# A change to a kernel

A Trainium2 kernel in raw Bass. Each change is traced through the code before it is run; then its result is given, and at the end why.

## The inputs

From the reference program:

~~~python
kernel_name = 'mk_gps_d1_gnn_r8_f2d083'
~~~

The reference program's inputs, by name, type and shape:

~~~text
x: float32 [6250, 256]
src: int32 [100000]
dst: int32 [100000]
edge_type_4: int32 [100000]
L0_gnn_edge_emb: float32 [4, 256]
L0_gnn_Wq: float32 [256, 256]
L0_gnn_bq: float32 [256]
L0_gnn_Wk: float32 [256, 256]
L0_gnn_bk: float32 [256]
L0_gnn_Wv: float32 [256, 256]
L0_gnn_bv: float32 [256]
L0_gnn_Ws: float32 [256, 256]
L0_gnn_bs: float32 [256]
L0_mix_w_qkv: float32 [256, 768]
L0_mix_b_qkv: float32 [768]
L0_mix_norm_g: float32 [256]
L0_mix_norm_b: float32 [256]
L0_mix_w_fc1: float32 [256, 768]
L0_mix_b_fc1: float32 [768]
L0_mix_w_fc2: float32 [768, 256]
L0_mix_b_fc2: float32 [256]
L0_ffn_Wr: float32 [256, 8]
L0_ffn_br: float32 [8]
L0_ffn_W1: float32 [8, 256, 256]
L0_ffn_b1: float32 [8, 256]
L0_ffn_g1: float32 [8, 256]
L0_ffn_be1: float32 [8, 256]
L0_ffn_m1: float32 [8, 256]
L0_ffn_v1: float32 [8, 256]
L0_ffn_W2: float32 [8, 256, 256]
L0_ffn_b2: float32 [8, 256]
L0_ffn_g2: float32 [8, 256]
L0_ffn_be2: float32 [8, 256]
L0_ffn_m2: float32 [8, 256]
L0_ffn_v2: float32 [8, 256]
L0_ffn_Wo: float32 [8, 256, 256]
L0_ffn_bo: float32 [8, 256]
~~~

## The kernel

This version passes the check below. Parts that the changes do not touch are left out, as marked.

~~~python
from contextlib import ExitStack
import concourse.bass as bass
from concourse import mybir
ALU = mybir.AluOpType
ACT = mybir.ActivationFunctionType
AX_X = mybir.AxisListType.X
F32 = mybir.dt.float32
BF16 = mybir.dt.bfloat16
I32 = mybir.dt.int32
U32 = mybir.dt.uint32
P = 128
BIG_NEG = -1.0e30
FAR = 1 << 20
def ds(start, size):
    return bass.ds(start, size)
def gps_layer_kernel(nc, x, src, dst, etype, edge_emb, Wq, bq, Wk, bk, Wv, bv, Ws, bs,
                     w_qkv, b_qkv, norm_g, norm_b, w_fc1, b_fc1, w_fc2, b_fc2,
                     Wr, br, W1, b1, g1, be1, m1, v1, W2, b2, g2, be2, m2, v2, Wo, bo, out):
    N, D = x.shape
    E = src.shape[0]
    NTYPE = edge_emb.shape[0]
    H, C = 4, 64
    NW = -(-N // P)
    TAIL = N - (NW - 1) * P
    ET = -(-E // P)
    G = 8
    NS = -(-(ET + NW) // G) * G
    NB = -(-NS // P)
    NSP = NB * P
    NGR = NS // G
    AC = D + H
# ... lines 32 to 40 left out
    TG = 4
    NG = (NW - 1) // TG
    NM = MH // P
# ... lines 44 to 49 stand in the diff
    def reuse(g, ring):
        return g + (1 + CREDIT - ring)
    srcS = nc.dram_tensor("edges_src", [(ET + 1) * P], I32, kind="Internal").ap()
# ... lines 53 to 57 left out
    relD = nc.dram_tensor("rel_rows", [NSP, P], BF16, kind="Internal").ap()
# ... lines 59 to 63 left out
    with ExitStack() as ctx:
        def sb(name, shape, dt):
            return ctx.enter_context(nc.sbuf_tensor(name, shape, dt))
        sems = {}
        def sem(name):
            if name not in sems:
                sems[name] = ctx.enter_context(nc.semaphore(name))
            return sems[name]
        nodes = sb("nodes", [P, NW * AC], F32)
        rows = sb("rows", [P, 16 * NSP + 8], F32)
        alpha = sb("alpha", [P, NSP * H], F32)
        srcC = sb("srcC", [P, NSP], U32)
        relC = sb("relC", [P, NSP], F32)
        relR = sb("relR", [P, NSP], F32)
        absR = sb("absR", [P, NSP], F32)
        work = sb("work", [P, 9280], F32)
        wrow = sb("wrow", [1, NSP], U32)
# ... lines 81 to 89 left out
        iota_f = sb("iota_f", [P, P], F32)
# ... lines 91 to 99 left out
        ps = ctx.enter_context(nc.psum_tensor("ps", [P, 8 * 512], F32))
        def bank(i, a=0, b=512):
            return ps[:, 512 * i + a:512 * i + b]
# ... lines 103 to 150 left out
        tcol_u = tiny[:, 48:56].bitcast(U32)
# ... lines 152 to 156 left out
        kS = [work[:, 2048 + 256 * k:2048 + 256 * (k + 1)] for k in range(2)]
        vsS = [work[:, 2560 + 512 * k:2560 + 512 * (k + 1)] for k in range(2)]
        mkv = [work[:, 3584 + 512 * k:3584 + 512 * (k + 1)] for k in range(2)]
# ... lines 160 to 172 stand in the diff
        bwR = rows[:, 2 * RW:3 * RW]
        penR = rows[:, 3 * RW:4 * RW]
# ... lines 175 to 180 stand in the diff
        def slot_n(i):
            return nodes[:, i * NSP:(i + 1) * NSP]
        def cut(t, at, n):
# ... lines 184 to 187 left out
        m_s = [cut(rows, W4 * (4 + b), W4) for b in range(2)]
        m_x1 = cut(rows, W4 * 6, W4)
# ... lines 190 to 192 left out
        assert W4 * 9 + NM * TG * P <= 16 * NSP
# ... lines 194 to 229 left out
            def link(ins):
                state[0] += 1
                ins.then_inc(sem(name), 1)
                eng.wait_ge(sem(name), state[0])
# ... lines 234 to 236 left out
        def _(sp):
            sp.dma_start(o_this, dst[0:E - 1].rearrange("(a b) -> a b", b=OC)).then_inc(sem("order_in"), 16)
            sp.dma_start(o_next, dst[1:E].rearrange("(a b) -> a b", b=OC)).then_inc(sem("order_in"), 16)
            sp.dma_start(srcS[0:E].rearrange("(a b) -> a b", a=160), src.rearrange("(a b) -> a b", a=160)).then_inc(sem("edges"), 16)
            sp.dma_start(dstS[0:E].rearrange("(a b) -> a b", a=160), dst.rearrange("(a b) -> a b", a=160)).then_inc(sem("edges"), 16)
            sp.wait_ge(sem("pads_set"), 1)
            one = lambda t, a, b: t[a:b].rearrange("(a b) -> a b", a=1)
            sp.dma_start(one(srcS, E, (ET + 1) * P), iota8_i[0:1, 0:(ET + 1) * P - E]).then_inc(sem("edges"), 16)
            sp.dma_start(one(dstS, E, ET * P), iota8_i[0:1, 256:256 + ET * P - E]).then_inc(sem("edges"), 16)
            sp.dma_start(one(dstS, ET * P, (ET + 1) * P), iota8_i[0:1, 384:384 + P]).then_inc(sem("edges"), 16)
# ... lines 247 to 255 left out
            sp.dma_start(nodes[0:TAIL, (NW - 1) * D:NW * D], x[(NW - 1) * P:N, :]).then_inc(sem("x_in"), 16)
# ... lines 257 to 280 left out
            sp.dma_start(xnD.rearrange("(t p) d -> p t d", p=P), nodes[:, 0:NW * D].rearrange("p (t d) -> p t d", d=D)).then_inc(sem("xn_out"), 16)
            sp.wait_ge(sem("xn_out"), 16)
            sp.sem_inc(sem("xn_stored"), 1)
            sp.sem_inc(sem("stored"), CREDIT)
            def store(t, k):
                sp.wait_ge(sem("qk_sb"), done(t))
                sp.dma_start(kD[ds(t * P, P), :], kS[k]).then_inc(sem("proj_out"), 16)
                sp.wait_ge(sem("vs_sb"), done(t))
                sp.dma_start(vD[ds(t * P, P), :], vsS[k][:, 0:D]).then_inc(sem("proj_out"), 16)
                sp.dma_start(sD[ds(t * P, P), :], vsS[k][:, D:2 * D]).then_inc(sem("proj_out"), 16)
                sp.wait_ge(sem("proj_out"), t * 48 + 48)
                sp.sem_inc(sem("stored"), 1)
# ... lines 293 to 302 left out
            def rel_load(j, b):
                sp.wait_ge(sem("oh_made"), reuse(j, 2))
                sp.dma_start(relq[b], relD[ds(j * G, G), :].rearrange("(a g) e -> a (g e)", a=1).partition_broadcast(P)).then_inc(sem(f"relq_in{b}"), 16)
            def tiles(t, g, n):
                return t[ds(g * (TG * P), n * P), :].rearrange("(t p) d -> p t d", p=P)
            def mix_load(g, b, n):
                for t, o in ((xnD, m_xn[b]), (sD, m_s[b])):
# ... lines 310 to 313 left out
                    sp.dma_start(m_x[b][0:TAIL, 0:D], x[(NW - 1) * P:N, :]).then_inc(sem(f"mix_rows{b}"), 16)
            def mix_store(g, n):
                sp.wait_ge(sem("m_out"), done(g))
# ... lines 317 to 341 stand in the diff
            sp.dma_start(e_bo, bo).then_inc(sem("exp_in"), 16)
            sp.dma_start(e_wr, Wr.rearrange("(k p) n -> p k n", p=P)).then_inc(sem("exp_in"), 16)
            sp.dma_start(e_br, br.rearrange("(a n) -> a n", a=1).partition_broadcast(P)).then_inc(sem("exp_in"), 16)
            for l, ws in enumerate(((g1, b1, be1, m1, v1), (g2, b2, be2, m2, v2))):
                for i, w in enumerate(ws):
                    sp.dma_start(e_prow[l][16 * i:16 * (i + 1), :], w.rearrange("e (k p) -> (e k) p", p=P)).then_inc(sem("exp_in"), 16)
            def res_load(g, b, n):
                sp.dma_start(f_res[b][:, 0:n * D].rearrange("p (t d) -> p t d", d=D), tiles(resD, g, n)).then_inc(sem(f"res_in{b}"), 16)
            def out_store(g, b, n):
                sp.wait_ge(sem("y_made"), done(g * NE + (NE - 1)))
                if n == TG:
                    sp.dma_start(tiles(out, g, n), f_y[b].rearrange("p (t d) -> p t d", d=D)).then_inc(sem("out_sent"), 16)
                else:
                    sp.dma_start(out[(NW - 1) * P:N, :], f_y[b][0:TAIL, 0:D]).then_inc(sem("out_sent"), 16)
# ... lines 356 to 362 stand in the diff
                if later:
                    sp.wait_ge(sem("y_init"), done(g))
                    res_load(g + 2, b, later)
                out_store(g, b, n)
            with sp.Fori(0, NG // 2 - 1) as it:
                for b in range(2):
                    experts(it * 2 + b, b, TG, TG)
            experts(NG - 2, 0, TG, 1)
            experts(NG - 1, 1, TG, 0)
            experts(NG, 0, 1, 0)
            sp.wait_ge(sem("out_sent"), 16 * (NG + 1))
        @block.gpsimd
        def _(pool):
            pool.iota(iota_s, pattern=[[1, NSP]], base=0, channel_multiplier=0, allow_small_or_imprecise_dtypes=True).then_inc(sem("iotas"), 1)
            pool.iota(iota_f[:, :], pattern=[[1, P]], base=0, channel_multiplier=0, allow_small_or_imprecise_dtypes=True).then_inc(sem("iotas"), 1)
            pool.iota(iota_p[:, :], pattern=[[0, 1]], base=0, channel_multiplier=1, allow_small_or_imprecise_dtypes=True).then_inc(sem("iotas"), 1)
            pool.iota(icol[:, 0:NB], pattern=[[P, NB]], base=0, channel_multiplier=1, allow_small_or_imprecise_dtypes=True).then_inc(sem("iotas"), 1)
            pool.memset(ident[:, :], 0.0).then_inc(sem("ident"), 1)
            pool.wait_ge(sem("ident"), 1)
            pool.affine_select(out=ident[:, :], in_=ident[:, :], compare_op=ALU.not_equal, fill=1.0,
                               base=0, pattern=[[-1, P]], channel_multiplier=1).then_inc(sem("ident"), 1)
            pool.memset(ones[:, :], 1.0).then_inc(sem("iotas"), 1)
            pool.wait_ge(sem("edges"), 80)
            pool.iota(iota8_i, pattern=[[1, NK], [0, G]], base=0, channel_multiplier=0).then_inc(sem("iotas"), 1)
# ... lines 387 to 391 left out
            def moved(ins):
# ... lines 393 to 395 left out
                pool.sem_inc(sem("sort_seen"), 1)
# ... lines 397 to 418 left out
            _, unsorted = nc.values_load_multi_w_load_instructions(o_flag, engines=(pool.engine,), min_val=0, max_val=1)
            with pool.If(unsorted[0]):
# ... lines 421 to 454 left out
                with pool.Fori(0, ET) as t:
# ... lines 456 to 461 left out
                    for i, o in ((0, dstT), (1, srcT)):
                        moved(pool.indirect_dma_start(out=o.rearrange("(a b) -> a b", b=1), out_offset=offset(t_place_u), in_=t_col[:, i:i + 1], in_offset=None))
# ... lines 464 to 468 left out
            pool.sem_inc(sem("edges_sorted"), 1)
            pool.wait_ge(sem("steps"), 1)
            for b in range(NB):
                for t, o in ((srcS, sg_i), (dstS, dg_i)):
# ... lines 473 to 494 stand in the diff
            act.sem_inc(sem("a_in"), CREDIT)
            act.sem_inc(sem("r4T_sb"), CREDIT)
            act.sem_inc(sem("xT_sb"), CREDIT)
# ... lines 498 to 501 left out
            def front(t, k):
                act.wait_ge(sem("xT_ps"), reuse(t, 2))
                act.activation(xs[k], nodes[:, ds(t * D, D)], ACT.Copy)
                act.activation(r4s[k], r4[:, ds(t * NTYPE, NTYPE)], ACT.Copy).then_inc(sem("a_in"), 1)
                act.wait_ge(sem("r4T_ps"), done(t))
                act.activation(r4T[k], bank(k, 0, P)[0:NTYPE, :], ACT.Copy).then_inc(sem("r4T_sb"), 1)
                act.wait_ge(sem("xT_ps"), done(t))
                act.wait_ge(sem("gram_ps"), reuse(t, 2))
                act.activation(xT[k], bank(2 + k), ACT.Copy).then_inc(sem("xT_sb"), 1)
# ... lines 511 to 514 left out
            act.sem_inc(sem("m_T_sb"), CREDIT)
            act.sem_inc(sem("m_std"), CREDIT)
            act.sem_inc(sem("gelu"), CREDIT)
            act.wait_ge(sem("a_neg"), 1)
            for i in range(2):
                act.activation(a_sm[:, i * C:(i + 1) * C], a_sm[:, i * C:(i + 1) * C], ACT.Exp, bias=a_v[1][:, i:i + 1],
                               scale=1.0 / C ** 0.5, accum_out=a_v[2][:, i:i + 1]).then_inc(sem("a_exp"), 1)
            def mix(g, p, n):
                if p == 0:
                    act.wait_ge(sem("m_T_ps"), done(g))
                    for i in range(NF):
                        ins = act.activation(m_T[:, i * TG * P:i * TG * P + n * P], bank(4 + i, 0, n * P), ACT.Copy)
                    ins.then_inc(sem("m_T_sb"), 1)
                if p == 1:
                    act.wait_ge(sem("m_var"), done(g))
                    act.activation(m_rs[:, 0:n], m_rs[:, 0:n], ACT.Sqrt).then_inc(sem("m_std"), 1)
                if p in (4, 5):
                    for i in range(NM // 2):
                        m = NM // 2 * (p - 4) + i
                        act.wait_ge(sem("fc1_ps"), done(g * NM + m))
                        act.activation(m_gT[:, m * TG * P:m * TG * P + n * P], bank(4 + m % 2, 0, n * P), ACT.Gelu,
                                       bias=m_col[:, 2 * NF + m:2 * NF + m + 1]).then_inc(sem("gelu"), 1)
            def pass1(g, n):
                for p in range(PIECES):
                    mix(g, p, n)
            with act.Fori(0, NG // 2) as it:
                for b in range(2):
                    pass1(it * 2 + b, TG)
            pass1(NG, 1)
            act.wait_ge(sem("shifted"), 1)
# ... lines 545 to 556 stand in the diff
            for l in range(2):
                ins = act.activation(e_sc[l], e_sc[l], ACT.Sqrt)
            ins.then_inc(sem("e_std"), 1)
            def first_part(g, b, n, q):
# ... lines 561 to 563 left out
                if q == 2:
                    act.wait_ge(sem("f_T_ps"), done(g))
                    for i in range(NF):
                        ins = act.activation(f_T[b][:, i * TG * P:i * TG * P + n * P], bank(6 + i, 0, n * P), ACT.Copy)
# ... lines 568 to 571 left out
                if q == 5:
                    act.wait_ge(sem("f_wT_ps"), done(g))
                    act.activation(f_wT[:, 0:n * P], bank(6, 0, n * P)[0:NE, :], ACT.Copy).then_inc(sem("f_wT_sb"), 1)
            def layer(l, u, e, n):
                s_ps, s_sb, o = (("l1_ps", "h1_sb", f_h1), ("l2_ps", "h2_sb", f_h2))[l]
                for m in range(NF):
# ... lines 578 to 580 left out
                    if m == 0 and l == 1:
                        act.wait_ge(sem("l3_ps"), reuse(u, 2))
# ... lines 583 to 601 left out
        def _(pe):
            for s in ("r4T_ps", "es_ps", "xT_ps", "qk_ps", "vs_ps", "mkv_ps", "gram_ps", "hist_ps", "qg_ps", "agg_ps", "m_T_ps", "x1_ps", "m_hT_ps", "fc1_ps",
                      "fc2_ps", "f_T_ps", "lg_ps", "f_wT_ps", "bo_ps", "l1_ps", "l2_ps", "l3_ps"):
                pe.sem_inc(sem(s), CREDIT)
# ... lines 606 to 623 left out
            turn(relR, 0).then_inc(sem("rel_ps"), 1)
# ... lines 625 to 627 left out
            pe.matmul(bank(4, 0, NK), loh[0][:, 0:P], koh[0][:, 0:NK], start=False, stop=False, skip_group_check=True).then_inc(sem("hist_zero"), 1)
            with pe.Fori(0, HT // (2 * G)) as it:
                for b in range(2):
                    c = it * 2 + b
                    pe.wait_ge(sem("oneh"), done(c))
# ... lines 633 to 643 left out
            def front(t, k):
                pe.wait_ge(sem("a_in"), done(t))
                pe.wait_ge(sem("xp_made"), reuse(t, 2))
# ... lines 647 to 649 left out
                pe.wait_ge(sem("xp_made"), done(t))
                pe.wait_ge(sem("xT_sb"), reuse(t, 2))
# ... lines 652 to 654 left out
            def project(t, k, n):
                pe.wait_ge(sem("xT_sb"), done(t))
                for s_ps, s_sb, bk_, lhs, w in (("mkv_ps", "mkv_sb", 6, 0, w_mix[:, :, D:3 * D]),
                                                ("qk_ps", "qk_sb", 4, 2, w_gnn[:, :, 0:2 * D]),
                                                ("vs_ps", "vs_sb", 5, 2, w_gnn[:, :, 2 * D:4 * D])):
                    pe.wait_ge(sem(s_sb), reuse(t, 1))
# ... lines 661 to 663 left out
                pe.wait_ge(sem("mkv_sb"), done(t))
# ... lines 665 to 695 left out
            pe.wait_ge(sem("qk_sb"), done(NW - 1))
            pe.wait_ge(sem("vs_sb"), done(NW - 1))
            def mix(g, b, p, n):
                if p == 0:
                    pe.wait_ge(sem(f"mix_rows{b}"), (g - b) * 24 + 48)
                    pe.wait_ge(sem("gelu"), done(g * NM - 1))
                    for t in range(n):
                        for i in range(NF):
                            last = pe.transpose(bank(4 + i, t * P, (t + 1) * P), m_xn[b][:, t * D + i * P:t * D + (i + 1) * P], ident[:, :])
                    last.then_inc(sem("m_T_ps"), 1)
                if p == 1:
                    pe.wait_ge(sem("m_T_sb"), done(g))
                    pe.wait_ge(sem("m_out"), reuse(g, 1))
                    for t in range(n):
                        for i in range(NF):
                            last = pe.matmul(bank(6 + t // 2, t % 2 * D, (t % 2 + 1) * D), m_T[:, i * TG * P + t * P:i * TG * P + (t + 1) * P], w_qf[:, i, :], start=(i == 0), stop=(i == 1))
                    last.then_inc(sem("x1_ps"), 1)
                if p == 3:
                    pe.wait_ge(sem("m_z"), done(g))
                    for t in range(n):
                        for i in range(NF):
                            last = pe.transpose(bank(4 + i, t * P, (t + 1) * P), m_xn[b][:, t * D + i * P:t * D + (i + 1) * P], ident[:, :])
                    last.then_inc(sem("m_hT_ps"), 1)
                if p in (4, 5):
                    pe.wait_ge(sem("m_hT_sb"), done(g))
                    for k in range(NM // 2):
                        m = NM // 2 * (p - 4) + k
                        if m >= 2:
                            pe.wait_ge(sem("gelu"), done(g * NM + (m - 2)))
                        for i in range(NF):
                            last = pe.matmul(bank(4 + m % 2, 0, n * P), w_f1[:, i, m * P:(m + 1) * P], m_hT[:, i * TG * P:i * TG * P + n * P], start=(i == 0), stop=(i == 1))
                        last.then_inc(sem("fc1_ps"), 1)
                if p in (6, 7):
                    pe.wait_ge(sem("gelu"), done(g * NM + (NM - 1)))
                    last = None
                    for t in range(2 * (p - 6), min(n, 2 * (p - 6) + 2)):
                        for m in range(NM):
                            last = pe.matmul(bank(6 + t // 2, t % 2 * D, (t % 2 + 1) * D), m_gT[:, m * TG * P + t * P:m * TG * P + (t + 1) * P], w_f2[:, m, :], start=(m == 0), stop=(m == NM - 1))
                    if p == 7 and last is not None or n == 1 and p == 6:
                        last.then_inc(sem("fc2_ps"), 1)
            def edges(j, b):
                _, win = nc.values_load_multi_w_load_instructions(wrow[0:1, ds(j * G, G)], engines=(pe.engine,), min_val=0, max_val=NW - 1)
                pe.wait_ge(sem("oh_made"), done(j))
                for h in range(2):
                    pe.wait_ge(sem("prod_made"), reuse(j * 2 + h, 2))
                    for g in range(4):
                        s = 4 * h + g
                        last = pe.matmul(ps[:, 1024 * h + 256 * g:1024 * h + 256 * (g + 1)], oh[b][:, s * P:(s + 1) * P],
                                         nodes[:, ds(win[s] * D, D)], start=True, stop=True)
                    last.then_inc(sem("qg_ps"), 1)
# ... lines 746 to 757 stand in the diff
                for b in range(NB):
                    last = pe.transpose(ps[:, 1024 * h + b * P:1024 * h + (b + 1) * P], al[:, h, b * P:(b + 1) * P], ident[:, :])
                last.then_inc(sem("row_turn"), 1)
            pe.wait_ge(sem("ends_made"), 1)
            for i in range(4):
                for b in range(NB):
                    last = pe.transpose(ps[0:H, 1024 * i + b * P:1024 * i + (b + 1) * P], ends[i][:, b * H:(b + 1) * H], ident[:, :])
            last.then_inc(sem("ends_turn"), 1)
            pe.wait_ge(sem("carry_made"), 1)
            for i in range(2):
                for b in range(NB):
                    last = pe.transpose(bank(i, b * H, (b + 1) * H), carry[i][:, b * P:(b + 1) * P], ident[0:H, 0:H])
# ... lines 770 to 772 left out
            for h in range(H):
                for b in range(NB):
                    n = h * NB + b
# ... lines 776 to 790 stand in the diff
            last.then_inc(sem("par_turn"), 1)
            def first_part(g, b, n, q):
                if q == 2:
                    pe.wait_ge(sem("f_z_made"), done(g))
                    pe.wait_ge(sem("y_init"), reuse(g, 1))
# ... lines 796 to 815 left out
            def layer(l, u, e, b, n):
# ... lines 817 to 819 left out
                for m in range(NF):
                    pe.wait_ge(sem(s_sb), reuse(u * NF + m, 2))
# ... lines 822 to 824 left out
            def last_layer(u, e, n):
                pe.wait_ge(sem("h2_sb"), done(u * NF + (NF - 1)))
                pe.wait_ge(sem("y_made"), reuse(u, 1))
# ... lines 828 to 831 left out
            def experts(g, b, n, nxt):
                for e in range(NE):
# ... lines 834 to 836 left out
                    elif nxt:
                        layer(0, g * NE + (e + 1), 0, 1 - b, nxt)
                    last_layer(g * NE + e, e, n)
                    if nxt:
                        first_part(g + 1, 1 - b, nxt, e)
# ... lines 842 to 845 left out
            with pe.Fori(0, NG // 2 - 1) as it:
                for b in range(2):
                    experts(it * 2 + b, b, TG, TG)
            experts(NG - 2, 0, TG, TG)
            experts(NG - 1, 1, TG, 1)
# ... lines 851 to 857 stand in the diff
            def link(ins):
                link_n[0] += 1
                ins.then_inc(sem("link"), 1)
                dve.wait_ge(sem("link"), link_n[0])
# ... lines 862 to 864 left out
            dve.memset(nodes[:, (NW - 1) * D:NW * D], 0.0).then_inc(sem("x_pad_set"), 1)
# ... lines 866 to 870 left out
            dve.tensor_reduce(o_sum[0:OR, :], o_gt, AX_X, ALU.add).then_inc(sem("order_seen"), 1)
# ... lines 872 to 891 left out
            for h in range(2):
                dve.tensor_tensor(cmp[0:1, h * w2:(h + 1) * w2], iota_s[0:1, h * w2:(h + 1) * w2], bank(1 + h, 0, w2)[0:1, :], ALU.subtract).then_inc(sem("t_row"), 1)
            dve.wait_ge(sem("t_row"), 2)
            link(dve.tensor_scalar(wrow[:, :], cmp[0:1, :], float(NW - 1), None, ALU.min))
            dve.sem_inc(sem("tcol_sb"), 1)
# ... lines 897 to 901 left out
            dve.scalar_tensor_tensor(out=key_f, in0=key_f, scalar=float(NTYPE), in1=hy_i, op0=ALU.mult, op1=ALU.add).then_inc(sem("hist_rows"), 1)
# ... lines 903 to 911 left out
            dve.tensor_copy(keyC, ps[:, 6 * 512:6 * 512 + HT]).then_inc(sem("hist_cols"), 1)
# ... lines 913 to 915 left out
            dve.tensor_copy(srcC[:, :], ps[:, 1024:1024 + NSP]).then_inc(sem("srcC_made"), 1)
            dve.wait_ge(sem("srcC_made"), 1)
            dve.tensor_copy(relB, relR[:, :]).then_inc(sem("relB_made"), 1)
# ... lines 919 to 923 left out
            dve.sem_inc(sem("hist_z"), 1)
            dve.wait_ge(sem("hist_zero"), 1)
            with dve.Fori(0, HT // (2 * G)) as it:
                for b in range(2):
                    c = it * 2 + b
                    dve.wait_ge(sem("hist_ps"), reuse(c, 2))
# ... lines 930 to 932 left out
                    ins.then_inc(sem("oneh"), 1)
            dve.wait_ge(sem("x_in"), 80)
            with dve.Fori(0, NW) as t:
                dve.bn_stats(stats[:, ds(t * 6, 6)], nodes[:, ds(t * D, D)]).then_inc(sem("bn"), 1)
# ... lines 937 to 943 left out
            with dve.Fori(0, NW) as t:
                dve.tensor_scalar(nodes[:, ds(t * D, D)], nodes[:, ds(t * D, D)], mv[:, ds(t * 2, 1)], rstd[:, ds(t, 1)],
                                  ALU.subtract, ALU.mult).then_inc(sem("xn_made"), 1)
# ... lines 947 to 952 left out
            dve.tensor_tensor(r4v, r4v, count.unsqueeze(2).broadcast_to([P, NW, NTYPE]), ALU.mult).then_inc(sem("r4_made"), 1)
# ... lines 954 to 956 left out
            def front(t, k):
                dve.wait_ge(sem("es_ps"), done(t))
                dve.tensor_tensor(xp[k], bank(k, P, P + D), xs[k], ALU.add).then_inc(sem("xp_made"), 1)
            def evacuate(t, k):
                dve.wait_ge(sem("mkv_ps"), done(t))
                dve.wait_ge(sem("gram_ps"), reuse(t, 2))
                dve.tensor_tensor(mkv[k], bank(6), b_mix[:, D:3 * D], ALU.add).then_inc(sem("mkv_sb"), 1)
                dve.wait_ge(sem("qk_ps"), done(t))
                dve.tensor_tensor(nodes[:, ds(t * D, D)], bank(4, 0, D), b_gnn[:, 0:D], ALU.add)
                dve.wait_ge(sem("stored"), reuse(t, 2))
                dve.tensor_tensor(kS[k], bank(4, D, 2 * D), b_gnn[:, D:2 * D], ALU.add).then_inc(sem("qk_sb"), 1)
                dve.wait_ge(sem("vs_ps"), done(t))
                dve.tensor_tensor(vsS[k], bank(5), b_gnn[:, 2 * D:4 * D], ALU.add).then_inc(sem("vs_sb"), 1)
# ... lines 970 to 987 left out
            dve.tensor_scalar(a_v[1], a_v[0], -1.0 / C ** 0.5, None, ALU.mult).then_inc(sem("a_neg"), 1)
# ... lines 989 to 1006 left out
            dve.sem_inc(sem("att_used"), 1)
            def chained(name, base):
                state = [0]
                def add(ins):
                    state[0] += 1
                    ins.then_inc(sem(name), 1)
                    dve.wait_ge(sem(name), base + state[0])
# ... lines 1014 to 1020 stand in the diff
                    dve.wait_ge(sem("x1_ps"), done(g))
                    dve.wait_ge(sem("res_stored"), reuse(g, 1))
                    go(dve.tensor_tensor(m_x1[:, 0:n * D], ps[:, 6 * 512:6 * 512 + n * D], m_xn[b][:, 0:n * D], ALU.add))
                    go(dve.tensor_tensor(three(m_x1), three(m_x1), brow(0), ALU.add))
                    for t in range(n):
                        ins = dve.bn_stats(m_st[:, t * 6:(t + 1) * 6], m_x1[:, t * D:(t + 1) * D])
                    go(ins)
                    dve.memset(spare[:, 1:2], 0.0)
                    for t in range(n):
                        ins = dve.bn_aggr(m_mv[:, t * 2:(t + 1) * 2], m_st[:, t * 6:(t + 1) * 6])
                    go(ins)
                    dve.tensor_scalar(m_rs[:, 0:n], m_mv[:, 0:2 * n].rearrange("p (t c) -> p c t", c=2)[:, 1, :], EPS, None, ALU.add).then_inc(sem("m_var"), 1)
                if p == 2:
                    dve.wait_ge(sem("m_std"), done(g))
                    go(dve.reciprocal(m_rs[:, 0:n], m_rs[:, 0:n]))
                    for t in range(n):
                        ins = dve.tensor_scalar(m_xn[b][:, t * D:(t + 1) * D], m_x1[:, t * D:(t + 1) * D], m_mv[:, 2 * t:2 * t + 1], m_rs[:, t:t + 1], ALU.subtract, ALU.mult)
                    ins.then_inc(sem("m_z"), 1)
                    dve.wait_ge(sem(f"mix_rows{b}"), (g - b) * 24 + 48)
                    go(dve.tensor_tensor(m_s[b][:, 0:n * D], m_s[b][:, 0:n * D], m_x[b][:, 0:n * D], ALU.add))
                if p == 3:
                    dve.wait_ge(sem("m_hT_ps"), done(g))
                    for i in range(NF):
                        ins = dve.tensor_scalar(m_hT[:, i * TG * P:i * TG * P + n * P], bank(4 + i, 0, n * P), m_col[:, i:i + 1], m_col[:, NF + i:NF + i + 1], ALU.mult, ALU.add)
                    ins.then_inc(sem("m_hT_sb"), 1)
                if p == 4:
# ... lines 1047 to 1083 stand in the diff
            link(dve.scalar_tensor_tensor(out=slot_n(10), in0=relR[:, :], scalar=float(P - 1), in1=slot_n(10), op0=ALU.is_gt, op1=ALU.add))
            link(dve.tensor_scalar(slot_n(10), slot_n(10), BIG_NEG, None, ALU.mult))
            inv = slot_n(10)
            fresh = slot_n(11)
            ab = absR[:, :].rearrange("p (b e) -> p b e", b=NB)
# ... lines 1089 to 1091 left out
            link(dve.tensor_scalar(penR.rearrange("p (h x) -> p h x", h=H), fresh.unsqueeze(1).broadcast_to([P, H, NSP]), BIG_NEG, None, ALU.mult))
            link(dve.memset(rows[:, 4 * RW:4 * RW + 1], BIG_NEG))
            for h in range(H):
                dve.wait_ge(sem("row_turn"), h + 1)
                link(dve.scalar_tensor_tensor(out=atR[:, h * NSP:(h + 1) * NSP], in0=ps[:, 1024 * h:1024 * h + NSP], scalar=1.0 / C ** 0.5,
# ... lines 1097 to 1111 left out
            dve.tensor_copy(ev[3], ab[:, :, P - 1:P].broadcast_to([P, NB, H])).then_inc(sem("ends_made"), 1)
# ... lines 1113 to 1127 left out
            link(dve.tensor_scalar(cont, cont, -BIG_NEG, BIG_NEG, ALU.mult, ALU.add))
            dve.memset(carry[0], BIG_NEG)
            link(dve.memset(carry[1], BIG_NEG))
            dve.tensor_tensor(carry[0][:, 1:NSP], fsc[:, 0:Z], cont[:, 1:NSP], ALU.add)
            dve.tensor_tensor(carry[1][:, 0:Z], bsc[:, 1:NSP], cont[:, 1:NSP], ALU.add).then_inc(sem("carry_made"), 1)
            dve.wait_ge(sem("carry_turn"), 1)
            for i, e in ((0, 0), (1, P - 1)):
                link(dve.tensor_tensor(av[:, :, :, e], sv[i], bank(i, 0, NB * H).rearrange("p (b h) -> p b h", b=NB), ALU.max))
            dve.sem_inc(sem("carry_in"), 1)
            scans()
            link(dve.tensor_tensor(fwR, fwR, bwR, ALU.max))
            for i, e in ((0, 0), (1, P - 1)):
# ... lines 1140 to 1172 stand in the diff
                ins = dve.tensor_scalar(e_sc[l], e_par[l][:, 64:80], 0.001, None, ALU.add)
            ins.then_inc(sem("e_var"), 1)
            dve.wait_ge(sem("e_std"), 1)
            for l in range(2):
                pg, pb, pbe, pm = [e_par[l][:, 16 * i:16 * (i + 1)] for i in range(4)]
                link(dve.reciprocal(e_sc[l], e_sc[l]))
                link(dve.tensor_tensor(e_sc[l], e_sc[l], pg, ALU.mult))
                link(dve.tensor_tensor(e_sh[l], pb, pm, ALU.subtract))
                link(dve.tensor_tensor(e_sh[l], e_sh[l], e_sc[l], ALU.mult))
                link(dve.tensor_tensor(e_sh[l], e_sh[l], pbe, ALU.add))
            dve.sem_inc(sem("e_ready"), 1)
            def first_part(g, b, m, n, q, go):
# ... lines 1185 to 1187 left out
                if q == 0:
                    go(dve.tensor_scalar(f_rc[:, 0:n * H].rearrange("p (t h) -> p t h", h=H), av[:, :, D:AC], 1e-16, None, ALU.add))
                    go(dve.reciprocal(f_rc[:, 0:n * H], f_rc[:, 0:n * H]))
                    dve.wait_ge(sem("y_stored"), reuse(g, 2))
# ... lines 1192 to 1209 left out
                if q == 3:
# ... lines 1211 to 1213 left out
                    dve.tensor_tensor(l3, l3, f_m[:, 0:n].unsqueeze(2).broadcast_to([P, n, NE]), ALU.subtract).then_inc(sem("f_sub"), 1)
                if q == 4:
# ... lines 1216 to 1218 left out
                    dve.tensor_tensor(f_w[b][:, 0:n * NE].rearrange("p (t e) -> p t e", e=NE), l3, f_m[:, 0:n].unsqueeze(2).broadcast_to([P, n, NE]), ALU.mult).then_inc(sem("f_w_made"), 1)
                if q == 6:
                    dve.wait_ge(sem("bo_ps"), done(g))
                    dve.tensor_tensor(y[:, 0:n * D], ps[:, 6 * 512:6 * 512 + n * D], y[:, 0:n * D], ALU.add).then_inc(sem("y_init"), 1)
            def experts(g, b, m, n, nxt):
                go, state = chained("fchain", (g + 1) * 11)
# ... lines 1225 to 1236 left out
            go, _ = chained("fchain", 0)
# ... lines 1238 to 1269 left out
~~~

## The check

Each version is built for the chip and then run in the instruction-level simulator with its race detector on. The run must end, and the outputs must be finite and agree with the reference within bounds. A version can fail by a data race, a semaphore race, a deadlock, NaN or inf, wrong values, a read of memory that it has not written, or a refusal by the build. The simulator fills memory that was never written with NaN and refuses most reads of bytes that still belong to an earlier tile.

## Change 1, to the kernel above

~~~diff
--- before.py
+++ after.py
@@ -44,6 +44,9 @@
     NF = D // P
     PIECES = NGR // (NG + 1)
     assert NW == NG * TG + 1 and NG % 2 == 0 and PIECES * (NG + 1) == NGR and PIECES == 8 and NE == 8
+    HG = G // 2
+    NHF = 2 * NGR
+    KV = 4
     CREDIT = 2
     def done(g):
         return g + (1 + CREDIT)
@@ -160,13 +163,12 @@
         r4s = [work[:, 4608 + 4 * k:4608 + 4 * (k + 1)] for k in range(2)]
         r4T = [work[0:NTYPE, 4616 + 128 * k:4616 + 128 * (k + 1)] for k in range(2)]
         gramS = work[:, 4900:4900 + 256]
-        kv = [work[:, G * AC * b:G * AC * (b + 1)] for b in range(2)]
+        kv = [work[:, HG * AC * b:HG * AC * (b + 1)].rearrange("p (g a) -> p g a", a=AC) for b in range(KV)]
         oh = [work[:, 2 * G * AC + G * P * b:2 * G * AC + G * P * (b + 1)] for b in range(2)]
-        prod = work[:, 2 * G * AC + 2 * G * P:2 * G * AC + 2 * G * P + G * D]
-        relq = [work[:, 2 * G * AC + 2 * G * P + G * D + G * P // 2 * b:
-                     2 * G * AC + 2 * G * P + G * D + G * P // 2 * (b + 1)].bitcast(BF16) for b in range(2)]
+        relq = [work[:, 2 * G * AC + 2 * G * P + G * P // 2 * b:2 * G * AC + 2 * G * P + G * P // 2 * (b + 1)].bitcast(BF16) for b in range(2)]
+        ohh = [work[:, 2 * G * AC + HG * P * b:2 * G * AC + HG * P * (b + 1)] for b in range(4)]
         idx = [tiny[:, 128 + G * b:128 + G * (b + 1)].bitcast(U32) for b in range(2)]
-        assert 2 * G * AC + 2 * G * P + G * D + G * P <= 9280
+        assert 2 * G * AC + 3 * G * P <= 9280
         RW = H * NSP
         atR = rows[:, 0:RW]
         fwR = rows[:, RW:2 * RW]
@@ -175,6 +177,11 @@
         penN = rows[:, 3 * RW + 1:4 * RW + 1]
         ends = [ends_all[:, i * NB * H:(i + 1) * NB * H] for i in range(4)]
         saved = [ends_all[:, (4 + i) * NB * H:(5 + i) * NB * H] for i in range(2)]
+        base_w = absR[0:1, 0:NSP // HG].bitcast(U32)
+        base_f = absR[0:1, NSP // 2:NSP // 2 + NSP // HG]
+        slot_w = relR[0:1, :].bitcast(U32)
+        zeros = absR[:, NSP - AC // 2:NSP].bitcast(BF16)
+        assert NSP // 2 + NSP // HG <= NSP - AC // 2
         def line(i):
             return nodes[0:H, i * NSP:(i + 1) * NSP]
         carry = [line(8), line(9)]
@@ -317,25 +324,30 @@
                 sp.dma_start(tiles(resD, g, n), m_x1[:, 0:n * D].rearrange("p (t d) -> p t d", d=D)).then_inc(sem("res_out"), 16)
                 sp.wait_ge(sem("res_out"), g * 16 + 16)
                 sp.sem_inc(sem("res_stored"), 1)
-            def pass1(g, b, n, nxt):
+            def pass1(g, b, nxt, before):
                 for p in range(PIECES):
-                    rel_load(g * PIECES + p, p % 2)
-                    if p == 0 and nxt:
+                    if g is not NG or p < PIECES - 2:
+                        rel_load(g * PIECES + (p + 2), p % 2)
+                    if p == 0 and before:
+                        mix_store(g - 1, before)
+                    if p == 1 and nxt:
                         if nxt == 1:
                             sp.wait_ge(sem("m_x_zero"), 1)
                         sp.wait_ge(sem("m_out"), reuse(g + 1, 2))
                         mix_load(g + 1, 1 - b, nxt)
-                mix_store(g, n)
             sp.sem_inc(sem("res_stored"), CREDIT)
             sp.wait_ge(sem("rel_out"), 16)
             sp.wait_ge(sem("att_used"), 1)
+            rel_load(0, 0)
+            rel_load(1, 1)
             mix_load(0, 0, TG)
+            pass1(0, 0, TG, 0)
             with sp.Fori(0, NG // 2 - 1) as it:
                 for b in range(2):
-                    pass1(it * 2 + b, b, TG, TG)
-            pass1(NG - 2, 0, TG, TG)
-            pass1(NG - 1, 1, TG, 1)
-            pass1(NG, 0, 1, 0)
+                    pass1(it * 2 + (b + 1), 1 - b, TG, TG)
+            pass1(NG - 1, 1, 1, TG)
+            pass1(NG, 0, 0, TG)
+            mix_store(NG, 1)
             sp.wait_ge(sem("ex_cols"), 1)
             for i, w in enumerate((W1, W2, Wo)):
                 sp.dma_start(rows[:, NE * NF * D * i:NE * NF * D * (i + 1)].rearrange("p (e n) -> p e n", n=D), w.rearrange("e (k p) n -> p (e k) n", p=P)).then_inc(sem("exp_in"), 16)
@@ -356,7 +368,7 @@
                 sp.wait_ge(sem("out_sent"), g * 16 + 16)
                 sp.sem_inc(sem("y_stored"), 1)
             sp.sem_inc(sem("y_stored"), CREDIT)
-            sp.wait_ge(sem("acc_made"), done(NGR * G - 1))
+            sp.wait_ge(sem("acc_made"), done(NHF - 1))
             res_load(0, 0, TG)
             res_load(1, 1, TG)
             def experts(g, b, n, later):
@@ -473,22 +485,26 @@
                     pool.indirect_dma_start(out=o[:, b * P:(b + 1) * P], out_offset=None, in_=t.rearrange("(t e) -> t e", e=P),
                                             in_offset=bass.IndirectOffsetOnAxis(ap=tcol_u[:, b:b + 1], axis=0)).then_inc(sem("rows_in"), 16)
             def gather(j, b, m, table):
+                pool.wait_ge(sem("kv_used"), j * 2 + 1)
                 pool.tensor_copy(idx[b], srcC[:, ds(m * G, G)]).then_inc(sem("idx_made"), 1)
                 pool.wait_ge(sem("idx_made"), j + 1)
                 pool.sem_inc(sem("gathers_begun"), 1)
-                for g in range(G):
-                    pool.indirect_dma_start(out=kv[b][:, g * AC:g * AC + D], out_offset=None, in_=table,
-                                            in_offset=bass.IndirectOffsetOnAxis(ap=idx[b][:, g:g + 1], axis=0)).then_inc(sem(f"kv_in{b}"), 16)
+                for h in range(2):
+                    if h:
+                        pool.wait_ge(sem("kv_used"), j * 2 + (h + 1))
+                        pool.sem_inc(sem("gathers_begun"), 1)
+                    for g in range(HG):
+                        pool.indirect_dma_start(out=kv[2 * b + h][:, g, 0:D], out_offset=None, in_=table,
+                                                in_offset=bass.IndirectOffsetOnAxis(ap=idx[b][:, HG * h + g:HG * h + g + 1], axis=0)).then_inc(sem(f"kv_in{2 * b + h}"), 16)
+            pool.sem_inc(sem("kv_used"), KV)
             pool.wait_ge(sem("proj_out"), NW * 48)
             pool.wait_ge(sem("srcC_made"), 1)
             pool.wait_ge(sem("att_used"), 1)
             with pool.Fori(0, NGR // 2) as it:
                 for b in range(2):
-                    pool.wait_ge(sem("kv_used"), reuse(it * 2 + b, 2))
                     gather(it * 2 + b, b, it * 2 + b, kD)
             with pool.Fori(0, NGR // 2) as it:
                 for b in range(2):
-                    pool.wait_ge(sem("kv_used"), reuse(it * 2 + (b + NGR), 2))
                     gather(it * 2 + (b + NGR), b, it * 2 + b, vD)
         @block.scalar
         def _(act):
@@ -545,12 +561,11 @@
             act.activation(atR, atR, ACT.Exp).then_inc(sem("ex_made"), 1)
             act.sem_inc(sem("ex_in"), CREDIT)
             act.wait_ge(sem("ex_cols"), 1)
-            with act.Fori(0, NGR // 2) as it:
-                for b in range(2):
-                    j = it * 2 + b
-                    act.wait_ge(sem("agg_used"), reuse(j, 2))
-                    act.activation(kv[b].rearrange("p (g a) -> p g a", g=G)[:, :, D:AC],
-                                   alpha[:, ds(j * (G * H), G * H)].rearrange("p (g h) -> p g h", g=G), ACT.Copy).then_inc(sem("ex_in"), 1)
+            with act.Fori(0, NHF // KV) as it:
+                for b in range(KV):
+                    i = it * KV + b
+                    act.wait_ge(sem("kv_used"), i + (NHF + 1))
+                    act.activation(kv[b][:, :, D:AC], alpha[:, ds(i * (HG * H), HG * H)].rearrange("p (g h) -> p g h", g=HG), ACT.Copy).then_inc(sem("ex_in"), 1)
             for q in ("f_std", "f_T_sb", "f_exp", "f_wT_sb", "h1_sb", "h2_sb"):
                 act.sem_inc(sem(q), CREDIT)
             act.wait_ge(sem("e_var"), 1)
@@ -746,12 +761,14 @@
             def pass1(g, b, n):
                 for p in range(PIECES):
                     mix(g, b, p, n)
-                    edges(g * PIECES + p, p % 2)
+                    if g is not NG or p < PIECES - 1:
+                        edges(g * PIECES + (p + 1), (p + 1) % 2)
+            edges(0, 0)
             with pe.Fori(0, NG // 2) as it:
                 for b in range(2):
                     pass1(it * 2 + b, b, TG)
             pass1(NG, 0, 1)
-            pe.wait_ge(sem("alpha_made"), done(2 * NGR - 1))
+            pe.wait_ge(sem("kv_used"), NHF + KV)
             pe.wait_ge(sem("alpha_pad"), 1)
             al = alpha[:, :].rearrange("p (s h) -> p h s", h=H)
             for h in range(H):
@@ -776,15 +793,20 @@
                     last = pe.transpose(ps[:, 1024 * h + b * P:1024 * h + (b + 1) * P], atR[:, n * P:(n + 1) * P], ident[:, :])
                 last.then_inc(sem("col_turn"), 1)
             pe.wait_ge(sem("ex_cols"), 1)
-            with pe.Fori(0, NGR // 2) as it:
-                for b in range(2):
-                    j = it * 2 + b
-                    pe.wait_ge(sem("oh2_made"), done(j))
-                    pe.wait_ge(sem("ex_in"), done(j))
-                    for g in range(G):
-                        pe.wait_ge(sem("acc_made"), reuse(j * G + g, 2))
-                        pe.matmul(bank(g % 2, 0, AC), oh[b][:, g * P:(g + 1) * P], kv[b][:, g * AC:(g + 1) * AC],
-                                  start=True, stop=True).then_inc(sem("agg_ps"), 1)
+            pe.wait_ge(sem("slots_made"), 1)
+            with pe.Fori(0, NHF // KV) as it:
+                for b in range(KV):
+                    i = it * KV + b
+                    _, place = nc.values_load_multi_w_load_instructions(slot_w[0:1, ds(i * HG, HG)], engines=(pe.engine,), min_val=0, max_val=HG - 1)
+                    pe.wait_ge(sem("acc_made"), reuse(i, 2))
+                    for g in range(HG):
+                        pe.matmul(bank(4 * (b % 2) + g, 0, AC), zeros[:, 0:P], zeros, start=True, stop=False, skip_group_check=True)
+                    pe.wait_ge(sem("oh2_made"), done(i))
+                    pe.wait_ge(sem("ex_in"), done(i))
+                    for g in range(HG):
+                        last = pe.matmul(ps[:, ds(place[g] * 512 + 2048 * (b % 2), AC)], ohh[b][:, g * P:(g + 1) * P], kv[b][:, g, :],
+                                         start=False, stop=False, skip_group_check=True)
+                    last.then_inc(sem("agg_ps"), 1)
             pe.wait_ge(sem("exp_in"), 256)
             for l in range(2):
                 last = pe.transpose(bank(2, l * 80, (l + 1) * 80), e_prow[l][0:80, :], ident[0:80, 0:80])
@@ -851,7 +873,7 @@
             experts(NG, 0, 1, 0)
         @block.vector
         def _(dve):
-            for s in ("oneh", "xp_made", "mkv_sb", "qk_sb", "vs_sb", "oh_made", "prod_made", "alpha_made", "kv_used", "oh2_made", "agg_used", "acc_made",
+            for s in ("oneh", "xp_made", "mkv_sb", "qk_sb", "vs_sb", "oh_made", "prod_made", "oh2_made", "acc_made",
                       "m_var", "m_z", "m_hT_sb", "m_out", "f_var", "f_z_made", "f_sub", "f_w_made", "y_init", "y_made"):
                 dve.sem_inc(sem(s), CREDIT)
             link_n = [0]
@@ -1014,7 +1036,12 @@
                 return add, state
             def halves(t, n):
                 return [(t[:, c * 2 * D:min(n, 2 * c + 2) * D], c, (min(n, 2 * c + 2) - 2 * c) * D) for c in range(-(-n // 2))]
-            def mix(g, b, p, n, go):
+            def mix_out(g, b, n):
+                dve.wait_ge(sem("fc2_ps"), done(g))
+                dve.tensor_tensor(m_x1[:, 0:n * D], ps[:, 6 * 512:6 * 512 + n * D], m_s[b][:, 0:n * D], ALU.add).then_inc(sem("m_out"), 1)
+            def mix(g, b, p, n, go, before):
+                if p == 0 and before:
+                    mix_out(g - 1, 1 - b, before)
                 three = lambda t: t[:, 0:n * D].rearrange("p (t d) -> p t d", d=D)
                 brow = lambda a: b_mix[:, a * D:(a + 1) * D].unsqueeze(1).broadcast_to([P, n, D])
                 if p == 1:
@@ -1047,37 +1074,36 @@
                     go(dve.tensor_tensor(m_s[b][:, 0:n * D], m_s[b][:, 0:n * D], m_x1[:, 0:n * D], ALU.add))
                 if p == 5:
                     go(dve.tensor_tensor(three(m_s[b]), three(m_s[b]), brow(1), ALU.add))
-                if p == 7:
-                    dve.wait_ge(sem("fc2_ps"), done(g))
-                    dve.tensor_tensor(m_x1[:, 0:n * D], ps[:, 6 * 512:6 * 512 + n * D], m_s[b][:, 0:n * D], ALU.add).then_inc(sem("m_out"), 1)
-            def scores(j, b, m):
+            def one_hots(j, b, m):
                 dve.wait_ge(sem(f"relq_in{b}"), m * 16 + 16)
                 dve.tensor_scalar(oh[b], relq[b], iota_p[:, 0:1], None, ALU.is_equal).then_inc(sem("oh_made"), 1)
-                dve.wait_ge(sem(f"kv_in{b}"), m * (16 * G) + 16 * G)
+            def scores(j, b, m):
                 for h in range(2):
+                    dve.wait_ge(sem(f"kv_in{2 * b + h}"), m * (16 * HG) + 16 * HG)
                     dve.wait_ge(sem("qg_ps"), done(j * 2 + h))
-                    dve.wait_ge(sem("alpha_made"), reuse(j * 2 + h, 2))
-                    dve.tensor_tensor(prod[:, 1024 * h:1024 * (h + 1)].rearrange("p (g d) -> p g d", g=4),
-                                      kv[b][:, 4 * h * AC:4 * (h + 1) * AC].rearrange("p (g a) -> p g a", g=4)[:, :, 0:D],
+                    dve.tensor_tensor(kv[2 * b + h][:, :, 0:D], kv[2 * b + h][:, :, 0:D],
                                       ps[:, 1024 * h:1024 * (h + 1)].rearrange("p (g d) -> p g d", g=4), ALU.mult).then_inc(sem("prod_made"), 1)
                 for h in range(2):
                     dve.wait_ge(sem("prod_made"), done(j * 2 + h))
-                    dve.tensor_reduce(alpha[:, ds((j * 2 + h) * (4 * H), 4 * H)], prod[:, 1024 * h:1024 * (h + 1)].rearrange("p (s c) -> p s c", c=C),
-                                      AX_X, ALU.add).then_inc(sem("alpha_made"), 1)
-                dve.sem_inc(sem("kv_used"), 1)
-            def pass1(g, b, n):
+                    dve.tensor_reduce(alpha[:, ds((j * 2 + h) * (4 * H), 4 * H)].rearrange("p (g h) -> p g h", g=HG),
+                                      kv[2 * b + h][:, :, 0:D].rearrange("p g (h c) -> p g h c", c=C), AX_X, ALU.add).then_inc(sem("kv_used"), 1)
+            def pass1(g, b, n, before=TG):
                 go, state = chained("mchain", g * 8)
                 for p in range(PIECES):
+                    if g is not NG or p < PIECES - 1:
+                        one_hots(g * PIECES + (p + 1), (p + 1) % 2, g * (PIECES // 2) + (p + 1) // 2)
                     scores(g * PIECES + p, p % 2, g * (PIECES // 2) + p // 2)
-                    mix(g, b, p, n, go)
+                    mix(g, b, p, n, go, before)
                 assert state[0] == 8
+            one_hots(0, 0, 0)
+            pass1(0, 0, TG, 0)
             with dve.Fori(0, NG // 2 - 1) as it:
                 for b in range(2):
-                    pass1(it * 2 + b, b, TG)
-            pass1(NG - 2, 0, TG)
+                    pass1(it * 2 + (b + 1), 1 - b, TG)
             dve.memset(m_x[0][:, 0:D], 0.0).then_inc(sem("m_x_zero"), 1)
             pass1(NG - 1, 1, TG)
             pass1(NG, 0, 1)
+            mix_out(NG, 0, 1)
             dve.memset(alpha[:, NGR * G * H:NSP * H], 0.0).then_inc(sem("alpha_pad"), 1)
             dve.wait_ge(sem("res_out"), 16 * (NG + 1))
             link(dve.tensor_scalar(slot_n(10), relR[:, :], 0.0, None, ALU.is_lt))
@@ -1140,33 +1166,44 @@
                 link(dve.tensor_copy(av[:, :, :, e], sv[i]))
             dve.tensor_tensor(atR, atR, fwR, ALU.subtract).then_inc(sem("shifted"), 1)
             dve.memset(nodes[:, :], 0.0).then_inc(sem("acc_zero"), 1)
+            dve.memset(zeros, 0.0)
+            link(dve.tensor_copy(base_f, wrow[0:1, :].rearrange("p (i g) -> p i g", g=HG)[:, :, 0]))
+            link(dve.tensor_scalar(base_f, base_f, float(NW - HG), None, ALU.min))
+            link(dve.tensor_copy(base_w, base_f))
+            dve.tensor_tensor(slot_w.rearrange("p (i g) -> p i g", g=HG), wrow[0:1, :].rearrange("p (i g) -> p i g", g=HG),
+                              base_f.unsqueeze(2).broadcast_to([1, NSP // HG, HG]), ALU.subtract).then_inc(sem("slots_made"), 1)
+            dve.wait_ge(sem("slots_made"), 1)
             for h in range(H):
                 dve.wait_ge(sem("col_turn"), h + 1)
                 ins = dve.tensor_copy(alpha[:, :].rearrange("p (s h) -> p h s", h=H)[:, h, :], ps[:, 1024 * h:1024 * h + NSP])
             ins.then_inc(sem("ex_cols"), 1)
             dve.wait_ge(sem("ex_cols"), 1)
             dve.wait_ge(sem("acc_zero"), 1)
-            with dve.Fori(0, NGR // 2) as it:
-                for b in range(2):
-                    j = it * 2 + b
-                    _, win = nc.values_load_multi_w_load_instructions(wrow[0:1, ds(j * G, G)], engines=(dve.engine,), min_val=0, max_val=NW - 1)
-                    dve.tensor_tensor(oh[b].rearrange("p (g n) -> p g n", g=G), relC[:, ds(j * G, G)].unsqueeze(2).broadcast_to([P, G, P]),
-                                      iota_f[:, :].unsqueeze(1).broadcast_to([P, G, P]), ALU.is_equal)
-                    dve.wait_ge(sem(f"kv_in{b}"), it * (16 * G) + (NGR // 2 * 16 * G + 16 * G))
-                    v4 = kv[b].rearrange("p (g a) -> p g a", g=G)[:, :, 0:D]
-                    for g in range(G):
-                        vg = kv[b][:, g * AC:g * AC + D].rearrange("p (h c) -> p h c", h=H)
-                        ins = dve.tensor_tensor(vg, vg, alpha[:, ds((j * G + g) * H, H)].unsqueeze(2).broadcast_to([P, H, C]), ALU.mult)
-                    ins.then_inc(sem("oh2_made"), 1)
-                    for g in range(G):
-                        i = j * G + g
-                        dve.wait_ge(sem("agg_ps"), done(i))
-                        dve.wait_ge(sem("acc_made"), done(i - 1))
-                        acc = nodes[:, ds(win[g] * AC, AC)]
-                        dve.tensor_tensor(acc, acc, bank(g % 2, 0, AC), ALU.add).then_inc(sem("acc_made"), 1)
-                    dve.sem_inc(sem("agg_used"), 1)
-                    dve.sem_inc(sem("kv_used"), 1)
-            dve.wait_ge(sem("acc_made"), done(NGR * G - 1))
+            def weigh(i, b, m):
+                dve.tensor_tensor(ohh[b].rearrange("p (g n) -> p g n", g=HG), relC[:, ds(i * HG, HG)].unsqueeze(2).broadcast_to([P, HG, P]),
+                                  iota_f[:, :].unsqueeze(1).broadcast_to([P, HG, P]), ALU.is_equal)
+                dve.wait_ge(sem(f"kv_in{b}"), m * (16 * HG) + (NHF // KV * 16 * HG + 16 * HG))
+                v4 = kv[b][:, :, 0:D].rearrange("p g (h c) -> p g h c", h=H)
+                dve.tensor_tensor(v4, v4, alpha[:, ds(i * (HG * H), HG * H)].rearrange("p (g h) -> p g h", g=HG).unsqueeze(3).broadcast_to([P, HG, H, C]),
+                                  ALU.mult).then_inc(sem("oh2_made"), 1)
+            def add_up(i, b):
+                _, base = nc.values_load_multi_w_load_instructions(base_w[0:1, ds(i, 1)], engines=(dve.engine,), min_val=0, max_val=NW - HG)
+                dve.wait_ge(sem("agg_ps"), done(i))
+                dve.sem_inc(sem("kv_used"), 1)
+                dve.wait_ge(sem("acc_made"), done(i - 1))
+                acc = nodes[:, ds(base[0] * AC, HG * AC)].rearrange("p (s a) -> p s a", s=HG)
+                dve.tensor_tensor(acc, acc, ps[:, 2048 * (b % 2):2048 * (b % 2 + 1)].rearrange("p (s a) -> p s a", s=HG)[:, :, 0:AC], ALU.add).then_inc(sem("acc_made"), 1)
+            weigh(0, 0, 0)
+            with dve.Fori(0, NHF // KV - 1) as it:
+                for b in range(KV):
+                    weigh(it * KV + (b + 1), (b + 1) % KV, it + (b + 1) // KV)
+                    add_up(it * KV + b, b)
+            for b in range(KV):
+                i = NHF - KV + b
+                if b < KV - 1:
+                    weigh(i + 1, b + 1, NHF // KV - 1)
+                add_up(i, b)
+            dve.wait_ge(sem("acc_made"), done(NHF - 1))
             dve.wait_ge(sem("par_turn"), 1)
             for l in range(2):
                 link(dve.tensor_copy(e_par[l], bank(2, l * 80, (l + 1) * 80)))
~~~

### Trace

1. Hunks in order.
 - Constants: HG=4, NHF=2*NGR, KV=4.
 - `kv` becomes four half buffers in `work`; `prod` goes, `relq` moves down, `ohh` gives four half one-hots over the `oh` bytes.
 - `base_w`, `base_f`, `zeros` sit in `absR`; `slot_w` sits in `relR`, all by bitcast or slice.
 - SP: `rel_load` runs two pieces ahead, and `mix_store` moves to the next pass.
 - Pool: `gather` works in halves, gated by `kv_used`.
 - ACT: the exponent copy runs per half, waiting on `kv_used`.
 - PE: `edges` runs one ahead. Aggregation zeroes four banks, then accumulates at a register-held bank.
 - DVE: CREDIT lists shrink; `mix_out`, `one_hots`, in-place `scores`, `weigh` and `add_up` are new.

2. Space in `work`. D=256 (the `qg` slices are 256 wide), H=4, AC=260. Four `kv` halves take 4*1040=4160=2*G*AC. `oh` ends at 4160+2048=6208, `relq` takes 2*512 words, ending at 7232, under 9280. `ohh` takes 4*512=2048, the same bytes as `oh`. The `work` aliases `kS`, `vsS`, `mkv`, `r4s` lie under 5000; the `att_used` and `proj_out` waits stand before the gathers and relq loads, as before. The new `one_hots(0, 0, 0)` writes `oh[0]` at 4160 to 5184, overlapping `r4s`, `r4T`, `gramS`, but waits for `relq_in0`, whose DMA follows `att_used`.

3. `kv_used` in pass 1. Pool adds KV=4 itself; DVE no longer credits it. `gather(j)` waits j*2+1, then j*2+2 for h=1. For j=0 these are 1 and 2, met by the credit. For j=2, waits 5 and 6 need one and two reductions, so buffers 0 and 1 are free. Buffer index 2b+h is half i=2j+h modulo 4, and reuse of half i needs i-3 reductions, namely half i-4 and before: i+1 = 4+(i-3). Correct. The removed `reuse` wait in Pool is replaced.

4. Is `idx[b]` overwritten while its second half's DMAs still read offsets? `gather(j)` rewrites `idx[b]` after kv_used ≥ 2j+1, so half 2j-4 is reduced. The second half of gather j-2 is half 2j-3, which needs kv_used 2j+2. At the `tensor_copy`, only half 2j-4 is known consumed; half 2j-3's indirect DMAs may be in flight. Do they still read `idx[b][:, 4:8]`? gather(j-1) intervenes: its second half waits (j-1)*2+2=2j, so kv_used ≥ 2j already, meaning only half 2j-5 is done. So half 2j-3's completion is not implied by any wait before the copy at j. The DVE does one more thing: its reductions occur in pairs. `scores(j-2)` multiplies both halves before reducing either: the loop over h of tensor_tensor waits `kv_in{2b}` and then `kv_in{2b+1}`, and the reductions come after. Half 2j-4's reduction, in the second loop, follows on DVE the wait on `kv_in` of half 2j-3. So kv_used=2j+1 implies half 2j-3 landed. Closed in pass one.

5. The same in pass two: gather j≥NGR+2 waits kv_used 2j+1, which comes from `add_up`. There `add_up(i)` increments after `agg_ps done(i)`. Let value half i'=2(j-NGR). The wait requires 2j+1-4 = 2j-3 increments: NHF reductions plus i'-3 from add_ups, i.e. those of halves up to i'-4. The DVE order is weigh(i+1), then add_up(i). Before add_up(i'-4), weigh(i'-3) ran and waited `kv_in` for half i'-3 (buffer (i'-3)%4). So half i'-3, the second half of the gather that used this idx, has landed before the increment. The order holds. The first value gathers, j=NGR, wait 2NGR+1, i.e. NHF-3 reductions, half NHF-4's, which again implies NHF-3 landed.

6. `kv_in` counts. Half h of gather j posts 4 DMAs of 16 = 64 to `kv_in{2b+h}`; scores waits m*64+64 with m=j//2. In `pass1(g,...)`, m = g*4+p//2 with PIECES=8, right. Weigh waits m*64 + NHF//4*64+64; NHF/4 = NGR/2 gathers per buffer. Right. Do several in-flight gathers share a semaphore? The next use of a buffer waits for consumption, so no.

7. ACT copy: waits kv_used ≥ i+NHF+1. For gathered half i's buffer to be free: credit 4 + NHF + (i-3) = i+NHF+1. It writes columns D:AC, DMAs write 0:D; disjoint. `ex_cols` precedes. PE reads buffer i%4 of half i-4 before `agg_ps`, which precedes the `kv_used` increment. But that increment is `dve.sem_inc` after the `dve.wait_ge` on agg_ps; a queue wait then sequencer increment: sound.

8. Does any `kv_used` total mislead? Pool's credit, DVE's `tensor_reduce` increments, and `sem_inc` are all additive. PE waits NHF+KV for all of alpha; further increments come only after `ex_cols`. Credit is from Pool before its waits. Fine. In `scores`, `alpha` slice (j*2+h)*16 of width 16 is 4 groups by 4 heads; shapes [P,4,4] and input [P,4,4,64], reduced X. Legal.

9. `prod_made`: the multiply of half waits `kv_in` and `qg_ps`; writes in place. PE's `qg_ps` bank reuse waits prod_made reuse(j*2+h,2), with done()=g+3 and reuse(g,2)=g+1: at 2 credit, half index needs i-1 products, i-2 finished. Banks 2h,2h+1; ok. `edges(j+1)` follows `mix(p)` on PE. Within it `oh_made done(j+1)` needs DVE's one_hots(j+1), issued before scores(j). `one_hots(j+1)` overwrites `oh[(j+1)%2]`, last read by edges(j-1); DVE waited `qg_ps done((j-1)*2+1)` in scores(j-1). Closed. The first `edges(0,0)` reads `nodes` q-rows: the waits `qk_sb` and `vs_sb` for NW-1 stand before.

10. `rel_load(j)` waits oh_made reuse(j,2)=j+1 = 2+(j-1), i.e. one-hots 0..j-2 made, so relq[b] is free. SP at pass g piece p issues j=g*8+p+2, up to total: for NG, p<6, last is NG*8+7 = NGR-1. `g is not NG` holds with NG an int passed as the same object; loop values are never NG itself. For pass1(NG, …) the identity is true.

11. Deadlock between mix and edges? SP pass g, p=0: rel_load(8g+2) waits one-hot 8g, which DVE makes in pass g-1 p=7. Then `mix_store(g-1)` waits m_out done(g-1), made by DVE in mix(g,p=0), after scores(8g). That scores needs edges(8g), issued by PE at the end of pass g-1 after mix p=7, which issues `fc2_ps`. Fine: mix_out waits fc2_ps of g-1. PE mix(g,0) waits `mix_rows{b}` for g, loaded by SP in pass g-1 p=1, and gelu. SP's p=1 mix_load(g+1,1-b) waits m_out reuse(g+1,2)=g+2, i.e. passes ≤g-1 out, and its buffers (m_s[1-b]) were read by mix_out(g-1). Good. `res_stored` reuse(g,1)=g+2: mix_store(g-1) complete at DVE p=1, no cycle. SP p=1's rel_load(8g+3) waits one-hot 8g+1, made at DVE pass g p=0 first. No cycle.

12. `m_x1` between: DVE mix_out(g-1) at pass g p=0 writes m_x1, then p=1 waits res_stored. Its read of `m_x1` in p=4 of g-1 is earlier. PSUM banks 6,7: PE p=1 waits `m_out reuse(g,1)`=g+2 so mix_out(g-1) done. `m_s` at p=5 uses chain `go`; mix_out comes later. `m_xn[1-b]`'s reload: DVE/PE reads of pass g-1 precede m_out. `m_x_zero` memset of m_x[0]: DVE runs it after pass NG-2, whose m_x[0] read at p=2 was linked. SP waits for it at pass NG-1 p=1. DVE reaches it after pass1(NG-2) which needs rel loads up to 8(NG-2)+8 = 8(NG-1), loaded by SP at pass NG-2 p=6. No cycle. DVE loop covers passes 1..NG-2, right: it*2+b+1 for NG-2 values.

13. `mchain` state must be 8 per pass: moved mix_out uses no go. The printed calls: p1 4, p2 2, p4 1, p5 1. Eight.

14. End of pass: the `res_out` wait of 16*(NG+1) needs mix_store(NG), after `mix_out(NG,0,1)`. SP's final `pass1(NG,0,0,TG)` then mix_store(NG,1). Good.

15. `base_f`, `zeros` in absR and `slot_w` in relR. absR is last read by `ab` before `ends_made`, and relR by DVE; printed later uses are before `shifted`. `zeros` bf16 width: AC/2 words gives 260 columns. Moving and stationary both bf16, writing 260 columns fp32 of a bank: legal. `dve.memset(zeros,0.0)` has no own increment, followed by linked `tensor_copy` and `slots_made`. PE waits `slots_made`, raised by a later DVE instruction; the engine's strict FIFO orders completion. The DVE chain: `base_w` copy linked before the subtraction, which reads base_f, also linked.

16. Is every slot-base in 0..3? base=min(win of first, NW-4); slot window minus base lies in 0..3 only if four successive slots span at most four windows. Each window has at least one slot when slots are consecutive (ET+NW slots), so windows rise by at most one per slot; `min(...,NW-1)` caps the padding. With the cap base=NW-4, slots ≤3. The code generating the row is left out, but NS budgeted as ET+NW agrees with each boundary taking one slot. `wrow` is U32 and its min-clamp holds.

17. Mixed dtype accumulation: first matmul bf16 zero `start=True`, clears bits of the bank and sets them over columns 0:260; later fp32 matmuls `start=False` add. All four banks of the half are zeroed before any accumulation. The Trainium skill's PSUM page says TensorE writes land in issue order. The banks' alternation: 4*(b%2); `acc_made reuse(i,2)`=i+1 means half i-2 added. Good, including DVE's read.

18. Dynamic PSUM address `ds(place[g]*512+2048*(b%2), AC)`: a race detector might treat it wholly; the other half banks 0-3 versus 4-7 would be read by DVE add_up(i-1) while PE writes. The register bound is HG-1, so the range 0..3 is known from `max_val`; in simulation the address is actual. The old code already used register-held `nodes` reads.

19. Bank 2 in the aggregation: `par_turn` transposes write bank(2) after the loop. NHF halves; last two occupy banks 0-3 (b=2) and 4-7 (b=3). PE transposes into bank 2 while DVE's add_up of half NHF-2 may still read banks 0-3. Before, banks 0 and 1 only were used. Is there a wait between? The PE sequence is `agg_ps`, then `pe.wait_ge(sem("exp_in"), 256)`, then the transpose. PE's last acc_made wait, reuse(NHF-1,2)=NHF, covers half NHF-3 only. `exp_in` is gated on SP by `ex_cols`, plus unseen waits, not by `acc_made` in the printed lines: SP's loads follow `ex_cols` immediately and the `acc_made` wait comes after. So DVE's read of bank 2 by add_up(NHF-2) is unordered with the transpose, and the transpose overwrites its columns of bank 2.

20. Could another line close it? `e_prow` loads, W1 into `rows` and others need only ex_cols in printed lines. DVE reads `par_turn` after `acc_made done(NHF-1)`, which orders the other direction only. Likewise `col_turn` before: banks 2h.. written by PE, read by DVE into alpha, then `ex_cols`; PE waits `ex_cols` before zeroing. Fine. Does the race actually show? DVE's add_up(NHF-2) is followed by its acc_made; PE runs the last half's matmuls (banks 4-7), needing `oh2_made done(NHF-1)`, i.e. weigh(NHF-1), which DVE issues before add_up(NHF-2). Thus PE, after weigh(NHF-1), does four matmuls, then transposes; DVE meanwhile does add_up(NHF-2) over 1040 elements. They overlap in time, and nothing orders them.

21. Weighing: the remaining places hold on the printed lines. The `bank(2, ...)` transpose after the loop is unordered with DVE's read of banks 0-3 for half NHF-2, since `exp_in` is met early. A race detector sees a missing order on every schedule. The forecast is a data race on PSUM bank 2.

Verdict before the run: it fails with a data race (chance of passing: 14 in 100).

### Result

The version failed with a data race.

~~~text
PsumBankConflict: PSUM bank conflict (core 0): PE WRITE(ps) and the earlier DVE READ(ps) both use PSUM bank 2, partitions 0-31, and nothing orders them: the earlier instruction is DVE instruction #2156 and engine PE is only synchronized with DVE instructions through #2155.
Prior Instruction I-9427 : DVE TensorTensor out=[dt.float32@nodes_set:R[DVE_tmp_9432][[12740, 128], [1, 1040]]] in=[dt.float32@nodes_set:R[DVE_tmp_9432][[12740, 128], [1, 1040]], dt.float32@ps_set:[[4096, 128], [512, 4], [1, 260]]] op=AluOpType.add  update:S[acc_made]++1
Current Instruction I-6371 :  PE Matmult wait:S[exp_in]>=256 out=[dt.float32@ps_set+1024:[[4096, 128], [1, 80]]] in=[dt.float32@ident_set:[[128, 80], [1, 80]], dt.float32@rows_set+12576:[[14344, 80], [1, 128]]] start_tensor_calc=True stop_tensor_calc=True is_transpose=True tile_size=(128, 128) tile_position=(0, 0) 
~~~

## Trying a fix

Step 19 found it. The DVE READ, instruction #2156, is the add of half NHF-2 over banks 0-3; the PE write at `ps_set+1024` is a transpose into `bank(2, ...)`, held only by `exp_in` at 256. PE is synchronized through #2155 and needs the final `acc_made` count.

~~~diff
--- before.py
+++ after.py
@@ -809,4 +809,5 @@
                     last.then_inc(sem("agg_ps"), 1)
             pe.wait_ge(sem("exp_in"), 256)
+            pe.wait_ge(sem("acc_made"), done(NHF - 1))
             for l in range(2):
                 last = pe.transpose(bank(2, l * 80, (l + 1) * 80), e_prow[l][0:80, :], ident[0:80, 0:80])
~~~

`acc_made` ends at 2 credits plus NHF adds, which equals `done(NHF - 1)`, so the wait can be met. DVE raises the last increment before it waits for `par_turn`, so no cycle forms. Every aggregation read of banks 0-7 then precedes the transposes and the expert matmuls. The patch takes no space. The remaining risk is a second fault in the later phase, which the first failure may have hidden. Chance of passing: 89 in 100.

The patched version passed the check.

The run confirms that the added wait closes the race and that no second fault in the later phase shows; the patched version was not run on a chip. It cures the fault. "needs the final `acc_made` count" asks for one more than bank 2 does: `done(NHF - 2)` covers its last read. The final count also waits for the addition in banks 4-7, giving up any overlap with it.

## Why change 1 failed

The message gives the rule: a PE write and a DVE read that use one PSUM bank on the same partitions need an order. Before the change the aggregation used only banks 0 and 1, through `bank(g % 2, 0, AC)`, so bank 2 was free for the parameter transposes without a wait for those additions.

The Trainium skill's PSUM page says a TensorE write meeting a VectorE read in one bank and quadrant raises `PSUM_COLLISION` and gives wrong data. A chip would be exposed whenever the two overlap in time, or whenever a transpose writes its columns of bank 2 before the addition has read them; not run.

The trace in hindsight. The forecast was right, and step 19 decided it. Its doubt about "unseen waits" closes on the page: sixteen printed `exp_in` DMAs of 16 make 256, and none of them is issued behind a printed wait for `acc_made`.

Step 20's "They overlap in time" is likely, not shown; the message shows only the missing order. Step 15, on the last reads of `absR` and `relR`, and step 16, on the slot budget, rested partly on left-out lines. The patched version keeps the register-held banks that step 18 doubted, and the check accepted them.

To carry over. When a change widens the PSUM banks that a loop uses, list every later PE write into the newly used banks and check that a wait covers the other engine's last reads, not just those up to the ring's depth before the end.
